# Residual graph network: two attention layers, gated relations, and recurrent propagation

A Trainium2 kernel in Tile, and a series of changes to it. Each change is traced through the code, then its result is given.

The kernel keeps all node features in `X` and the adjacency in `A`, as 16 groups of four 128-row tiles with two 64-node graphs in each tile. In the first phase `alternate` interleaves two generators, layer 0 of group g and layer 1 of group g - 1. TensorE multiplies and transposes into PSUM, VectorE and ScalarE evacuate and apply the softmax, and GpSimd adds the residual into `X`. A flag computed from the largest adjacency value then chooses `all_relations` or `loop_relation` at run time, and the last phase runs three gated recurrent steps per group and stores the result. Each phase opens its own pools and closes them at its end, while `const` stays allocated throughout. The printed code sets no semaphores: data dependencies and the release of pool slots, both tracked from the traced accesses, order the engines.

## The inputs

The reference program's inputs, by name, type and shape:

~~~text
x: float32 [128, 64, 256]
adj: int32 [128, 64, 64]
nodemask: float32 [128, 64]
L0_gnn_W: float32 [256, 256]
L0_gnn_a_src: float32 [4, 64]
L0_gnn_a_dst: float32 [4, 64]
L1_gnn_W: float32 [256, 256]
L1_gnn_a: float32 [512, 1]
L2_gnn_W_fwd: float32 [256, 256]
L2_gnn_W_bwd: float32 [256, 256]
L2_gnn_W_loop: float32 [256, 256]
L2_gnn_Wg_fwd: float32 [256, 256]
L2_gnn_Wg_bwd: float32 [256, 256]
L2_gnn_Wg_loop: float32 [256, 256]
L2_gnn_b_fwd: float32 [39, 256]
L2_gnn_b_bwd: float32 [39, 256]
L2_gnn_b_loop: float32 [1, 256]
L2_gnn_bg_fwd: float32 [39, 256]
L2_gnn_bg_bwd: float32 [39, 256]
L2_gnn_bg_loop: float32 [1, 256]
L3_gnn_weight: float32 [3, 256, 256]
L3_gnn_w_ih: float32 [768, 256]
L3_gnn_w_hh: float32 [768, 256]
L3_gnn_b_ih: float32 [768]
L3_gnn_b_hh: float32 [768]
~~~

## The kernel

This version passes the check below.

~~~python
from contextlib import ExitStack
import concourse.bass as bass
import concourse.tile as tile
from concourse import mybir
from concourse._compat import with_exitstack
from concourse.masks import make_identity
F32 = mybir.dt.float32
I32 = mybir.dt.int32
AF = mybir.ActivationFunctionType
ALU = mybir.AluOpType
AX = mybir.AxisListType
PSUM = bass.MemoryType.PSUM
P = 128
N = 64
D = 256
K = D // P
G = 4
T = G * P
H, F = 4, 64
NEG0 = -1000000000.0
NEG1 = -9000000000000000.0
ALPHA = 0.2
EPS = 1e-5
NREL = 39
RC = 5
LAYERS = 3
def rows(ap, p=P):
    return ap.rearrange("(k p) f -> p k f", p=p)
def over_partitions(ap, n):
    return bass.AP(tensor=ap.tensor, offset=ap.offset, ap=[[0, P], [1, n]])
def alternate(jobs):
    ended = object()
    while jobs:
        jobs = [j for j in jobs if next(j, ended) is not ended]
@with_exitstack
def kernel_body(
    ctx: ExitStack,
    tc: tile.TileContext,
    x: bass.AP,
    adj: bass.AP,
    W0: bass.AP,
    a_src: bass.AP,
    a_dst: bass.AP,
    W1: bass.AP,
    a1: bass.AP,
    W_fwd: bass.AP,
    W_bwd: bass.AP,
    W_loop: bass.AP,
    Wg_fwd: bass.AP,
    Wg_bwd: bass.AP,
    Wg_loop: bass.AP,
    b_fwd: bass.AP,
    b_bwd: bass.AP,
    b_loop: bass.AP,
    bg_fwd: bass.AP,
    bg_bwd: bass.AP,
    bg_loop: bass.AP,
    weight: bass.AP,
    w_ih: bass.AP,
    w_hh: bass.AP,
    b_ih: bass.AP,
    b_hh: bass.AP,
    out: bass.AP,
):
    nc = tc.nc
    B = x.shape[0]
    NP = B * N // P
    NG = NP // G
    xr = x.rearrange("b n d -> (b n) d").rearrange("(t q) d -> q t d", q=P)
    ar = adj.rearrange("b n m -> (b n) m").rearrange("(t q) m -> q t m", q=P)
    outr = out.rearrange("b n d -> (b n) d").rearrange("(t q) d -> q t d", q=P)
    const = ctx.enter_context(tc.tile_pool(name="const", bufs=1))
    X = const.tile([P, NP, D], F32, name="X")
    A = const.tile([P, NP, N], I32, name="A")
    def load_group(g):
        s = slice(g * G, (g + 1) * G)
        nc.sync.dma_start(A[:, s, :], ar[:, s, :])
        nc.sync.dma_start(X[:, s, :], xr[:, s, :])
    w0e = const.tile([P, K, D + 2 * H], F32, name="w0e")
    w1e = const.tile([P, K, D + 2], F32, name="w1e")
    nc.scalar.dma_start(w0e[:, :, :D], rows(W0))
    load_group(0)
    nc.scalar.dma_start(w1e[:, :, :D], rows(W1))
    ident = const.tile([P, P], F32, name="ident")
    make_identity(nc, ident)
    same = const.tile([P, P], F32, name="same")
    nc.vector.memset(same, 0.0)
    diag = const.tile([P, N], F32, name="diag")
    for s in range(2):
        h = slice(s * N, (s + 1) * N)
        nc.vector.memset(same[h, h], 1.0)
        nc.vector.tensor_copy(diag[h, :], ident[h, h])
    neg0 = const.tile([P, 1], F32, name="neg0")
    nc.vector.memset(neg0, NEG0)
    neg1 = const.tile([P, 1], F32, name="neg1")
    nc.vector.memset(neg1, NEG1)
    mhalf = const.tile([P, G], F32, name="mhalf")
    nc.vector.memset(mhalf, -0.5)
    amax = const.tile([P, NG], F32, name="amax")
    flag = const.tile([1, 1], I32, name="flag")
    wl = const.tile([P, K, 2 * D], F32, name="wl")
    bl = const.tile([P, 2, K], F32, name="bl")
    wc = const.tile([P, LAYERS, K, 3 * D], F32, name="wc")
    whh = const.tile([P, K, 3 * D], F32, name="whh")
    bi = const.tile([P, 6], F32, name="bi")
    bh = const.tile([P, 6], F32, name="bh")
    brz = const.tile([P, 4], F32, name="brz")
    def layernorm_T(work, psum, src, hT, natural=None):
        st = work.tile([P, G, 6], F32, name="st")
        mv = work.tile([P, G, 2], F32, name="mv")
        for p in range(G):
            nc.vector.bn_stats(st[:, p, :], src[:, p, :])
            nc.vector.bn_aggr(mv[:, p, :], st[:, p, :])
        var = work.tile([P, G], F32, name="var")
        rstd = work.tile([P, G], F32, name="rstd")
        nc.vector.tensor_scalar(var, mv[:, :, 1], EPS, None, op0=ALU.add)
        nc.gpsimd.tensor_tensor(rstd, var, mhalf, ALU.pow)
        hn = work.tile([P, G, D], F32, name="hn")
        for p in range(G):
            nc.vector.tensor_scalar(
                hn[:, p, :], src[:, p, :], mv[:, p, 0:1], rstd[:, p : p + 1],
                op0=ALU.subtract, op1=ALU.mult,
            )
        for k in range(K):
            pt = psum.tile([P, T], F32, name="tp")
            for p in range(G):
                nc.tensor.transpose(pt[:, p * P : (p + 1) * P], hn[:, p, k * P : (k + 1) * P], ident)
            nc.scalar.activation(hT[:, k, :], pt, AF.Relu)
        if natural is not None:
            nc.vector.tensor_scalar(natural, hn, 0.0, None, op0=ALU.max)
    def transpose_blocks(psum, dst, src, rblocks):
        for k in range(K):
            for r0 in range(0, rblocks, 4):
                n = min(4, rblocks - r0)
                pt = psum.tile([P, T], F32, name="tp")
                for r in range(n):
                    nc.tensor.transpose(pt[:, r * P : (r + 1) * P], src[:, r0 + r, k * P : (k + 1) * P], ident)
                nc.vector.tensor_copy(dst[:, k, r0 * P : (r0 + n) * P], pt[:, : n * P])
    def relational_weights(work, psum, w, W, Wg):
        wn = work.tile([P, K, D], F32, name="wn")
        gn = work.tile([P, K, D], F32, name="gn")
        nc.scalar.dma_start(wn, rows(W))
        nc.scalar.dma_start(gn, rows(Wg))
        gT = work.tile([P, K, D], F32, name="gT")
        transpose_blocks(psum, gT, gn, K)
        transpose_blocks(psum, w[:, :, :D], wn, K)
        for f in range(K):
            pm = psum.tile([P, 512], F32, name="mm")
            for k in range(K):
                nc.tensor.matmul(
                    pm[:, :D], wn[:, k, f * P : (f + 1) * P], gT[:, k, :], start=(k == 0), stop=(k == K - 1)
                )
            nc.vector.tensor_copy(w[:, f, D:], pm[:, :D])
    with ExitStack() as s1:
        work = s1.enter_context(tc.tile_pool(name="att", bufs=2))
        once = s1.enter_context(tc.tile_pool(name="att1", bufs=1))
        psum = s1.enter_context(tc.tile_pool(name="att_ps", bufs=2, space=PSUM))
        for w, heads, pieces in ((w0e, H, (a_src, a_dst)), (w1e, 1, (a1[:D], a1[D:]))):
            for i, a in enumerate(pieces):
                ab = once.tile([P, D], F32, name="ab")
                nc.scalar.dma_start(ab, over_partitions(a, D))
                wa = once.tile([P, K, D], F32, name="wa")
                nc.vector.tensor_tensor(wa, w[:, :, :D], ab[:, None, :].to_broadcast([P, K, D]), ALU.mult)
                nc.vector.tensor_reduce(
                    w[:, :, D + i * heads : D + (i + 1) * heads],
                    wa.rearrange("p k (h f) -> p k h f", h=heads), AX.X, ALU.add,
                )
        EB = []
        for i in range(2):
            e = once.tile([P, G * H, P], F32, name=f"eb{i}")
            nc.gpsimd.memset(e, 0.0)
            EB.append(e)
        def attention(g, heads, we, neg):
            fo = D // heads
            gh = G * heads
            s = slice(g * G, (g + 1) * G)
            src = X[:, s, :]
            hT = work.tile([P, K, T], F32, name="hT")
            layernorm_T(work, psum, src, hT)
            yield
            wh = work.tile([P, G, D + H], F32, name="wh")
            wv = wh[:, :, : D + heads].rearrange("p g (h f) -> p g h f", h=heads)
            nc.gpsimd.memset(wv[:, :, :, fo:], 1.0)
            es = work.tile([P, G, 2 * H], F32, name="es")
            for p in range(G):
                pm = psum.tile([P, 512], F32, name="mm")
                for k in range(K):
                    nc.tensor.matmul(
                        pm[:, : D + 2 * heads], hT[:, k, p * P : (p + 1) * P], we[:, k, :],
                        start=(k == 0), stop=(k == K - 1),
                    )
                nc.scalar.copy(wv[:, p, :, :fo], pm[:, :D].rearrange("p (h f) -> p h f", h=heads))
                nc.vector.tensor_copy(es[:, p, : 2 * heads], pm[:, D : D + 2 * heads])
            yield
            dg = work.tile([P, G * H, N], F32, name="dg", tag="tmp")
            dgv = dg[:, :gh, :].rearrange("p (g h) j -> p g h j", g=G)
            nc.gpsimd.tensor_tensor(
                dgv,
                diag[:, None, None, :].to_broadcast([P, G, heads, N]),
                es[:, :, heads : 2 * heads, None].to_broadcast([P, G, heads, N]),
                ALU.mult,
            )
            pe = psum.tile([P, G * H, N], F32, name="pe", bufs=1)
            step = 512 // N
            for c in range(0, gh, step):
                n = min(step, gh - c)
                nc.tensor.matmul(pe[:, c : c + n, :], same, dg[:, c : c + n, :], start=True, stop=True)
            yield
            t = work.tile([P, G * H, N], F32, name="t")
            tv = t[:, :gh, :]
            t4 = tv.rearrange("p (g h) j -> p g h j", g=G)
            nc.vector.tensor_tensor(
                t4,
                pe[:, :gh, :].rearrange("p (g h) j -> p g h j", g=G),
                es[:, :, :heads, None].to_broadcast([P, G, heads, N]),
                ALU.add,
            )
            nc.vector.scalar_tensor_tensor(tv, tv, ALPHA, tv, op0=ALU.mult, op1=ALU.max)
            off = work.tile([P, G, N], I32, name="off")
            nc.vector.tensor_scalar(off, A[:, s, :], 0.0, None, op0=ALU.is_le)
            nc.vector.copy_predicated(
                t4,
                off[:, :, None, :].to_broadcast([P, G, heads, N]),
                neg[:, :, None, None].to_broadcast([P, G, heads, N]),
            )
            mx = work.tile([P, G * H], F32, name="mx")
            nc.vector.tensor_reduce(mx[:, :gh], tv, AX.X, ALU.max)
            nc.vector.tensor_tensor(tv, tv, mx[:, :gh, None].to_broadcast([P, gh, N]), ALU.subtract)
            eb = EB[g % 2]
            for half in range(2):
                b = slice(half * N, (half + 1) * N)
                nc.scalar.activation(eb[b, :gh, b], tv[b], AF.Exp)
            yield
            o = work.tile([P, G, heads, fo], F32, name="o")
            pt = None
            for p in range(G):
                if heads == H or p == 0:
                    pt = psum.tile([P, T], F32, name="tp")
                    ec = work.tile([P, 4, P], F32, name="ec")
                    first = p * heads
                    for h in range(4):
                        nc.tensor.transpose(pt[:, h * P : (h + 1) * P], eb[:, first + h, :], ident)
                    nc.vector.tensor_copy(ec, pt.rearrange("p (h i) -> p h i", h=4))
                po = psum.tile([P, 512], F32, name="mm2")
                pv = po[:, : D + heads].rearrange("p (h f) -> p h f", h=heads)
                for h in range(heads):
                    nc.tensor.matmul(
                        pv[:, h, :], ec[:, p * heads + h - first, :], wv[:, p, h, :], start=True, stop=True
                    )
                rec = work.tile([P, H], F32, name="rec")
                nc.vector.reciprocal(rec[:, :heads], pv[:, :, fo])
                nc.vector.tensor_tensor(
                    o[:, p], pv[:, :, :fo], rec[:, :heads, None].to_broadcast([P, heads, fo]), ALU.mult
                )
            yield
            of = o.rearrange("p g h f -> p g (h f)")
            em = work.tile([P, G, D], F32, name="em", tag="tmp")
            nc.vector.tensor_scalar(em, of, 0.0, None, op0=ALU.min)
            nc.scalar.activation(em, em, AF.Exp)
            nc.vector.scalar_tensor_tensor(em, em, -1.0, of, op0=ALU.add, op1=ALU.max)
            nc.gpsimd.tensor_tensor(src, src, em, ALU.add)
        def later_weights():
            relational_weights(once, psum, wl, W_loop, Wg_loop)
            ihn = once.tile([P, 6, D], F32, name="ihn")
            nc.scalar.dma_start(ihn, rows(w_ih))
            ihT = once.tile([P, K, 3 * D], F32, name="ihT")
            transpose_blocks(psum, ihT, ihn, 6)
            hhn = once.tile([P, 6, D], F32, name="ihn")
            nc.scalar.dma_start(hhn, rows(w_hh))
            transpose_blocks(psum, whh, hhn, 6)
            for i in range(LAYERS):
                wn = once.tile([P, K, D], F32, name="wn")
                nc.scalar.dma_start(wn, rows(weight[i]))
                wT = once.tile([P, K, D], F32, name="gT")
                transpose_blocks(psum, wT, wn, K)
                for f in range(K):
                    for c0, c1 in ((0, 512), (512, 3 * D)):
                        pm = psum.tile([P, 512], F32, name="mm")
                        for k in range(K):
                            nc.tensor.matmul(
                                pm[:, : c1 - c0], wT[:, k, f * P : (f + 1) * P], ihT[:, k, c0:c1],
                                start=(k == 0), stop=(k == K - 1),
                            )
                        nc.vector.tensor_copy(wc[:, i, f, c0:c1], pm[:, : c1 - c0])
            with nc.allow_non_contiguous_dma(reason="biases onto partitions"):
                nc.scalar.dma_start(bl[:, 0, :], b_loop.rearrange("o (c p) -> p (o c)", p=P))
                nc.scalar.dma_start(bl[:, 1, :], bg_loop.rearrange("o (c p) -> p (o c)", p=P))
                nc.scalar.dma_start(bi, b_ih.rearrange("(c p) -> p c", p=P))
                nc.scalar.dma_start(bh, b_hh.rearrange("(c p) -> p c", p=P))
            nc.vector.tensor_tensor(brz, bi[:, :4], bh[:, :4], ALU.add)
        for g in range(NG + 1):
            jobs = []
            if g + 1 < NG:
                load_group(g + 1)
            if g < NG:
                nc.vector.tensor_reduce(amax[:, g : g + 1], A[:, g * G : (g + 1) * G, :], AX.XY, ALU.max)
                jobs.append(attention(g, H, w0e, neg0))
            if g > 0:
                jobs.append(attention(g - 1, 1, w1e, neg1))
            alternate(jobs)
            if g == 0:
                later_weights()
        am = once.tile([P, 1], F32, name="am")
        nc.vector.tensor_reduce(am, amax, AX.X, ALU.max)
        pt = psum.tile([P, T], F32, name="tp")
        nc.tensor.transpose(pt[:1, :P], am, ident)
        amr = once.tile([1, 1], F32, name="amr")
        nc.vector.tensor_reduce(amr, pt[:1, :P], AX.X, ALU.max)
        nc.vector.tensor_scalar(flag, amr, 2.0, None, op0=ALU.is_ge)
    def block_diagonal(dst, src, scalar, op):
        for half in range(2):
            b = slice(half * N, (half + 1) * N)
            nc.vector.tensor_scalar(dst[b, :, b], src[b], scalar, None, op0=op)
    def all_relations():
        with ExitStack() as s2:
            keep = s2.enter_context(tc.tile_pool(name="rel1", bufs=1))
            work = s2.enter_context(tc.tile_pool(name="rel", bufs=2))
            psum = s2.enter_context(tc.tile_pool(name="rel_ps", bufs=2, space=PSUM))
            wf = keep.tile([P, K, 2 * D], F32, name="wf")
            wb = keep.tile([P, K, 2 * D], F32, name="wb")
            relational_weights(keep, psum, wf, W_fwd, Wg_fwd)
            relational_weights(keep, psum, wb, W_bwd, Wg_bwd)
            rel = keep.tile([P, NREL + 1], F32, name="rel")
            nc.gpsimd.iota(rel, pattern=[[1, NREL + 1]], base=1, channel_multiplier=0,
                           allow_small_or_imprecise_dtypes=True)
            AB = keep.tile([P, G, P], F32, name="AB")
            nc.vector.memset(AB, 0.0)
            chunks = [(wl, b_loop, bg_loop, False, 0, 0, 1)]
            for w, b, bg, turned in ((wf, b_fwd, bg_fwd, True), (wb, b_bwd, bg_bwd, False)):
                for r in range(0, NREL, RC):
                    chunks.append((w, b, bg, turned, 1, r, min(RC, NREL - r)))
            with tc.For_i(0, NP, G) as p0:
                xg = X[:, bass.ds(p0, G), :]
                hT = work.tile([P, K, T], F32, name="hT", bufs=1)
                layernorm_T(work, psum, xg, hT)
                block_diagonal(AB, A[:, bass.ds(p0, G), :], 0.0, ALU.add)
                ABT = work.tile([P, G, P], F32, name="ABT", bufs=1)
                pt = psum.tile([P, T], F32, name="tp")
                for p in range(G):
                    nc.tensor.transpose(pt[:, p * P : (p + 1) * P], AB[:, p, :], ident)
                nc.vector.tensor_copy(ABT, pt.rearrange("p (g i) -> p g i", g=G))
                acc = [psum.tile([P, 512], F32, name=f"acc{p}", bufs=1) for p in range(G)]
                last_w, hg = None, None
                for c, (w, b, bg, turned, first, r, n) in enumerate(chunks):
                    if w is not last_w:
                        last_w = w
                        hg = work.tile([P, G, 2, D], F32, name="hg")
                        for p in range(G):
                            pm = psum.tile([P, 512], F32, name="mm")
                            for k in range(K):
                                nc.tensor.matmul(
                                    pm, hT[:, k, p * P : (p + 1) * P], w[:, k, :],
                                    start=(k == 0), stop=(k == K - 1),
                                )
                            nc.scalar.copy(hg[:, p], pm.rearrange("p (s d) -> p s d", s=2))
                    bt = work.tile([P, RC, D], F32, name="bt")
                    gt = work.tile([P, RC, D], F32, name="gt")
                    nc.sync.dma_start(bt[:, :n, :], over_partitions(b[r : r + n], n * D))
                    nc.scalar.dma_start(gt[:, :n, :], over_partitions(bg[r : r + n], n * D))
                    for p in range(G):
                        sg = work.tile([P, RC, D], F32, name="sg")
                        nc.gpsimd.tensor_tensor(
                            sg[:, :n, :], gt[:, :n, :], hg[:, p, 1:2, :].to_broadcast([P, n, D]), ALU.add
                        )
                        nc.scalar.activation(sg[:, :n, :], sg[:, :n, :], AF.Sigmoid)
                        v = work.tile([P, RC, D], F32, name="v")
                        nc.vector.tensor_tensor(
                            v[:, :n, :], bt[:, :n, :], hg[:, p, 0:1, :].to_broadcast([P, n, D]), ALU.add
                        )
                        nc.vector.tensor_tensor(v[:, :n, :], v[:, :n, :], sg[:, :n, :], ALU.mult)
                        oh = work.tile([P, RC, P], F32, name="oh")
                        edges = ABT if turned else AB
                        nc.vector.tensor_tensor(
                            oh[:, :n, :],
                            edges[:, p : p + 1, :].to_broadcast([P, n, P]),
                            rel[:, first + r : first + r + n, None].to_broadcast([P, n, P]),
                            ALU.is_equal,
                        )
                        for i in range(n):
                            nc.tensor.matmul(
                                acc[p][:, :D], oh[:, i, :], v[:, i, :],
                                start=(c == 0 and i == 0), stop=(c == len(chunks) - 1 and i == n - 1),
                            )
                for p in range(G):
                    xp = X[:, bass.ds(p0 + p, 1), :].rearrange("p o d -> p (o d)")
                    nc.vector.scalar_tensor_tensor(xp, acc[p][:, :D], 0.0, xp, op0=ALU.max, op1=ALU.add)
    def loop_relation():
        with ExitStack() as s2:
            keep = s2.enter_context(tc.tile_pool(name="loop1", bufs=1))
            work = s2.enter_context(tc.tile_pool(name="loop", bufs=2))
            psum = s2.enter_context(tc.tile_pool(name="loop_ps", bufs=2, space=PSUM))
            OH = []
            for i in range(2):
                t = keep.tile([P, G, P], F32, name=f"oh{i}")
                nc.gpsimd.memset(t, 0.0)
                OH.append(t)
            for g in range(NG):
                s = slice(g * G, (g + 1) * G)
                hT = work.tile([P, K, T], F32, name="hT")
                layernorm_T(work, psum, X[:, s, :], hT)
                oh = OH[g % 2]
                block_diagonal(oh, A[:, s, :], 1.0, ALU.is_equal)
                vT = work.tile([P, K, T], F32, name="vT")
                for c in range(K):
                    pgh = []
                    for part in range(2):
                        pm = psum.tile([P, T], F32, name="mm")
                        col = part * D + c * P
                        for k in range(K):
                            nc.tensor.matmul(
                                pm, wl[:, k, col : col + P], hT[:, k, :], start=(k == 0), stop=(k == K - 1)
                            )
                        pgh.append(pm)
                    sg = work.tile([P, T], F32, name="sg")
                    nc.scalar.activation(sg, pgh[1], AF.Sigmoid, bias=bl[:, 1, c : c + 1])
                    nc.vector.scalar_tensor_tensor(
                        vT[:, c, :], pgh[0], bl[:, 0, c : c + 1], sg, op0=ALU.add, op1=ALU.mult
                    )
                v = work.tile([P, G, D], F32, name="v")
                for q in range(G // 2):
                    pt = psum.tile([P, 2, D], F32, name="tp")
                    po = psum.tile([P, 2, D], F32, name="mm2")
                    ps = slice(2 * q, 2 * q + 2)
                    for i in range(2):
                        p = 2 * q + i
                        for c in range(K):
                            nc.tensor.transpose(
                                pt[:, i, c * P : (c + 1) * P], vT[:, c, p * P : (p + 1) * P], ident
                            )
                    nc.scalar.copy(v[:, ps, :], pt)
                    for i in range(2):
                        p = 2 * q + i
                        nc.tensor.matmul(po[:, i, :], oh[:, p, :], v[:, p, :], start=True, stop=True)
                    xs = X[:, g * G + 2 * q : g * G + 2 * q + 2, :]
                    nc.vector.scalar_tensor_tensor(xs, po, 0.0, xs, op0=ALU.max, op1=ALU.add)
    above = nc.values_load(flag[0:1, 0:1], min_val=0, max_val=1)
    with tc.If(above > 0) as branch:
        all_relations()
    with branch.Else():
        loop_relation()
    with ExitStack() as s3:
        keep = s3.enter_context(tc.tile_pool(name="gru1", bufs=1))
        work = s3.enter_context(tc.tile_pool(name="gru", bufs=2))
        psum = s3.enter_context(tc.tile_pool(name="gru_ps", bufs=2, space=PSUM))
        ABD = []
        for i in range(2):
            t = keep.tile([P, G, P], F32, name=f"abd{i}")
            nc.gpsimd.memset(t, 0.0)
            ABD.append(t)
        for g in range(NG):
            s = slice(g * G, (g + 1) * G)
            hT = work.tile([P, K, T], F32, name="hT")
            hnat = work.tile([P, G, D], F32, name="hnat")
            layernorm_T(work, psum, X[:, s, :], hT, natural=hnat)
            abd = ABD[g % 2]
            block_diagonal(abd, A[:, s, :], 0.0, ALU.not_equal)
            for i in range(LAYERS):
                aT = work.tile([P, K, T], F32, name="aT")
                for c in range(K):
                    pa = psum.tile([P, T], F32, name="tp")
                    for p in range(G):
                        nc.tensor.matmul(
                            pa[:, p * P : (p + 1) * P], hnat[:, p, c * P : (c + 1) * P], abd[:, p, :],
                            start=True, stop=True,
                        )
                    nc.vector.tensor_copy(aT[:, c, :], pa)
                def gate(name, chunk, terms):
                    pg = psum.tile([P, T], F32, name=name)
                    ops = [(w[:, k, chunk * P : (chunk + 1) * P], m[:, k, :]) for w, m in terms for k in range(K)]
                    for j, (l, r) in enumerate(ops):
                        nc.tensor.matmul(pg, l, r, start=(j == 0), stop=(j == len(ops) - 1))
                    return pg
                into, own = (wc[:, i], aT), (whh, hT)
                hnew = work.tile([P, K, T], F32, name="hT")
                for c in range(K):
                    pr = gate("rz", c, (own, into))
                    ph = gate("nn", 4 + c, (own,))
                    pi = gate("nn", 4 + c, (into,))
                    pz = gate("rz", 2 + c, (own, into))
                    r = work.tile([P, T], F32, name="r")
                    nc.scalar.activation(r, pr, AF.Sigmoid, bias=brz[:, c : c + 1])
                    t = work.tile([P, T], F32, name="t")
                    nc.vector.scalar_tensor_tensor(t, ph, bh[:, 4 + c : 5 + c], r, op0=ALU.add, op1=ALU.mult)
                    nc.vector.tensor_tensor(t, t, pi, ALU.add)
                    nt = work.tile([P, T], F32, name="nt")
                    nc.scalar.activation(nt, t, AF.Tanh, bias=bi[:, 4 + c : 5 + c])
                    z = work.tile([P, T], F32, name="z")
                    nc.scalar.activation(z, pz, AF.Sigmoid, bias=brz[:, 2 + c : 3 + c])
                    d = work.tile([P, T], F32, name="d")
                    nc.gpsimd.tensor_tensor(d, hT[:, c, :], nt, ALU.subtract)
                    nc.gpsimd.tensor_tensor(d, d, z, ALU.mult)
                    nc.vector.tensor_tensor(hnew[:, c, :], nt, d, ALU.add)
                hT = hnew
                last = i == LAYERS - 1
                hnat = work.tile([P, G, D], F32, name="hnat")
                for q in range(G // 2):
                    pt = psum.tile([P, 2, D], F32, name="ht")
                    ps = slice(2 * q, 2 * q + 2)
                    for j in range(2):
                        p = 2 * q + j
                        for c in range(K):
                            nc.tensor.transpose(
                                pt[:, j, c * P : (c + 1) * P], hT[:, c, p * P : (p + 1) * P], ident
                            )
                    if last:
                        xs = X[:, g * G + 2 * q : g * G + 2 * q + 2, :]
                        nc.vector.tensor_tensor(hnat[:, ps, :], pt, xs, ALU.add)
                    else:
                        nc.vector.tensor_copy(hnat[:, ps, :], pt)
                if last:
                    nc.sync.dma_start(outr[:, s, :], hnat)
_INS = [
    "x", "adj", "L0_gnn_W", "L0_gnn_a_src", "L0_gnn_a_dst", "L1_gnn_W", "L1_gnn_a",
    "L2_gnn_W_fwd", "L2_gnn_W_bwd", "L2_gnn_W_loop", "L2_gnn_Wg_fwd", "L2_gnn_Wg_bwd", "L2_gnn_Wg_loop",
    "L2_gnn_b_fwd", "L2_gnn_b_bwd", "L2_gnn_b_loop", "L2_gnn_bg_fwd", "L2_gnn_bg_bwd", "L2_gnn_bg_loop",
    "L3_gnn_weight", "L3_gnn_w_ih", "L3_gnn_w_hh", "L3_gnn_b_ih", "L3_gnn_b_hh",
]
_OUTS = [((128, 64, 256), "float32")]
def kernel(**inputs):
    import numpy as _np
    import concourse.bacc as _bacc
    import concourse.tile as _tile
    from concourse import mybir as _mybir
    from concourse.bass_utils import run_bass_kernel_spmd as _run
    nc = _bacc.Bacc("TRN2", target_bir_lowering=False, num_devices=1)
    arrays, args = {}, []
    for name in _INS:
        a = _np.ascontiguousarray(inputs[name])
        arrays[f"in_{name}_dram"] = a
        args.append(nc.dram_tensor(f"in_{name}_dram", a.shape, _mybir.dt.from_np(a.dtype), kind="ExternalInput").ap())
    for i, (shape, dtype) in enumerate(_OUTS):
        dt = _mybir.dt.from_np(_np.dtype(dtype))
        args.append(nc.dram_tensor(f"out_{i}_dram", shape, dt, kind="ExternalOutput").ap())
    with _tile.TileContext(nc) as tc:
        kernel_body(tc, *args)
    r = _run(nc, [arrays], core_ids=[0])
    got = tuple(r.results[0][f"out_{i}_dram"] for i in range(len(_OUTS)))
    return got[0]
~~~

## The check

Each version is built for the chip and then run in the instruction-level simulator with its race detector on. The run must end, and the outputs must be finite and agree with the reference within bounds. A version can fail by a data race (a PSUM bank conflict among them), a semaphore race, a deadlock, NaN or inf, wrong values, a read of memory that it has not written, or a refusal by the build. The simulator fills memory that was never written with NaN and refuses most reads of bytes that still belong to an earlier tile. Tile gives a tile its slot at its first write; tiles of one tag take their slots in the order in which the code first writes them, while other ready work may be reordered; a deadlock over slots is found when the kernel is built.

## Change 1, to the kernel above

~~~diff
--- before.py
+++ after.py
@@ -22,7 +22,7 @@
 ALPHA = 0.2
 EPS = 1e-5
 NREL = 39
-RC = 5
+RC = 6
 LAYERS = 3
 def rows(ap, p=P):
     return ap.rearrange("(k p) f -> p k f", p=p)
~~~

The change raises RC from 5 to 6, so all_relations handles up to six relations per chunk and its tiles bt, gt, sg, v and oh grow with it. Two things are to be checked: whether the last chunk of each direction, with n = min(RC, NREL - r), still covers exactly the remaining relations, and whether the pools const, rel1 and rel together fit in one SBUF partition.

`chunks` steps through `range(0, NREL, RC)`, so `r` takes 0, 6, 12, 18, 24, 30 and 36. Six chunks have n = 6 and the last has `min(6, 39 - 36)` = 3, which makes 39 per direction. With `first` = 1 the last chunk reads columns 37 to 39 of the 40 in `rel`. Coverage is exact.

`const` takes 116,384 bytes of a partition, with `X` at 65,536, `wc` at 18,432 and `A` at 16,384. `rel1` adds 16,544 for `wf`, `wb`, `wn`, `gn`, `gT`, `rel` and `AB`. In the pool `rel` the layernorm tiles take 2 × 4,288, `hT` 4,096, `ABT` 2,048 and `hg` 2 × 8,192, together 31,104. `bt`, `gt`, `sg` and `v` are now 6 × 1,024 each and `oh` 6 × 512; two slots of each make 55,296. The pool needs 86,400.

The three pools need 219,328 bytes. The Trainium skill's page "SBUF — State Buffer" leaves about 208 KiB, or 212,992. The pool `rel`, opened last, cannot be placed and the build stops.

Verdict: the build refuses it.

Result: the version was refused by the build.

~~~text
ValueError: Not enough space for pool "rel" with 84.375 kb per partition, max_allocated=0 in MemoryType.SB. There was 78.03125 kb per partition left
  Pool allocated at kernel.py:317
  line 535, in kernel: kernel_body(tc, *args)
~~~

## Change 2, to the kernel above

~~~diff
--- before.py
+++ after.py
@@ -157,9 +157,9 @@
         psum = s1.enter_context(tc.tile_pool(name="att_ps", bufs=2, space=PSUM))
         for w, heads, pieces in ((w0e, H, (a_src, a_dst)), (w1e, 1, (a1[:D], a1[D:]))):
             for i, a in enumerate(pieces):
-                ab = once.tile([P, D], F32, name="ab")
+                ab = once.tile([P, D], F32, name="ab", bufs=2)
                 nc.scalar.dma_start(ab, over_partitions(a, D))
-                wa = once.tile([P, K, D], F32, name="wa")
+                wa = once.tile([P, K, D], F32, name="wa", bufs=2)
                 nc.vector.tensor_tensor(wa, w[:, :, :D], ab[:, None, :].to_broadcast([P, K, D]), ALU.mult)
                 nc.vector.tensor_reduce(
                     w[:, :, D + i * heads : D + (i + 1) * heads],
~~~

The change gives ab and wa two slots each in the pool att1, where each had one. Two things are to be checked: whether the pools const, att and att1 together fit in the usable bytes of an SBUF partition, and whether each tensor_reduce into the last columns of w0e or w1e reads the wa built from its own piece.

`att` has `bufs=2`. One slot of every tag holds 4,288 bytes of layernorm tiles, 4,096 each for `hT`, `tmp`, `t` and `o`, 4,160 for `wh`, 2,048 for `ec`, 1,024 for `off` and 224 for `es`, `mx` and `rec`. That is 28,128, or 56,256 for two. `const` holds 116,384. `att1` holds `eb0` and `eb1` at 8,192 each, `ihn` and `ihT` at 6,144 each, `wn`, `gn` and `gT` at 2,048 each, `am` and `amr` padded to 32 each, and now 2 × 1,024 for `ab` and 2 × 2,048 for `wa`: 41,024.

The sum is 213,664 bytes. The Trainium skill's page "SBUF — State Buffer" gives 224 KiB less 16 KiB of descriptor scratch, 212,992. `att1`, opened after the other two, does not fit, and the build is refused.

In each of the four rounds `tensor_tensor` writes the `wa` object that the same round's `tensor_reduce` reads, into its own columns from `D + i * heads`. The pairing is right, but the pool's size decides.

Verdict: the build refuses it.

Result: the version was refused by the build.

~~~text
ValueError: Not enough space for pool "att1" with 40.0625 kb per partition, max_allocated=0 in MemoryType.SB. There was 39.25 kb per partition left
  Pool allocated at kernel.py:156
  line 535, in kernel: kernel_body(tc, *args)
~~~

## Change 3, to the kernel above

~~~diff
--- before.py
+++ after.py
@@ -28,10 +28,6 @@
     return ap.rearrange("(k p) f -> p k f", p=p)
 def over_partitions(ap, n):
     return bass.AP(tensor=ap.tensor, offset=ap.offset, ap=[[0, P], [1, n]])
-def alternate(jobs):
-    ended = object()
-    while jobs:
-        jobs = [j for j in jobs if next(j, ended) is not ended]
 @with_exitstack
 def kernel_body(
     ctx: ExitStack,
@@ -170,14 +166,13 @@
             e = once.tile([P, G * H, P], F32, name=f"eb{i}")
             nc.gpsimd.memset(e, 0.0)
             EB.append(e)
-        def attention(g, heads, we, neg):
+        def attention(g, layer, heads, we, neg):
             fo = D // heads
             gh = G * heads
             s = slice(g * G, (g + 1) * G)
             src = X[:, s, :]
             hT = work.tile([P, K, T], F32, name="hT")
             layernorm_T(work, psum, src, hT)
-            yield
             wh = work.tile([P, G, D + H], F32, name="wh")
             wv = wh[:, :, : D + heads].rearrange("p g (h f) -> p g h f", h=heads)
             nc.gpsimd.memset(wv[:, :, :, fo:], 1.0)
@@ -191,7 +186,6 @@
                     )
                 nc.scalar.copy(wv[:, p, :, :fo], pm[:, :D].rearrange("p (h f) -> p h f", h=heads))
                 nc.vector.tensor_copy(es[:, p, : 2 * heads], pm[:, D : D + 2 * heads])
-            yield
             dg = work.tile([P, G * H, N], F32, name="dg", tag="tmp")
             dgv = dg[:, :gh, :].rearrange("p (g h) j -> p g h j", g=G)
             nc.gpsimd.tensor_tensor(
@@ -205,7 +199,6 @@
             for c in range(0, gh, step):
                 n = min(step, gh - c)
                 nc.tensor.matmul(pe[:, c : c + n, :], same, dg[:, c : c + n, :], start=True, stop=True)
-            yield
             t = work.tile([P, G * H, N], F32, name="t")
             tv = t[:, :gh, :]
             t4 = tv.rearrange("p (g h) j -> p g h j", g=G)
@@ -230,7 +223,6 @@
             for half in range(2):
                 b = slice(half * N, (half + 1) * N)
                 nc.scalar.activation(eb[b, :gh, b], tv[b], AF.Exp)
-            yield
             o = work.tile([P, G, heads, fo], F32, name="o")
             pt = None
             for p in range(G):
@@ -252,7 +244,6 @@
                 nc.vector.tensor_tensor(
                     o[:, p], pv[:, :, :fo], rec[:, :heads, None].to_broadcast([P, heads, fo]), ALU.mult
                 )
-            yield
             of = o.rearrange("p g h f -> p g (h f)")
             em = work.tile([P, G, D], F32, name="em", tag="tmp")
             nc.vector.tensor_scalar(em, of, 0.0, None, op0=ALU.min)
@@ -288,16 +279,12 @@
                 nc.scalar.dma_start(bi, b_ih.rearrange("(c p) -> p c", p=P))
                 nc.scalar.dma_start(bh, b_hh.rearrange("(c p) -> p c", p=P))
             nc.vector.tensor_tensor(brz, bi[:, :4], bh[:, :4], ALU.add)
-        for g in range(NG + 1):
-            jobs = []
+        for g in range(NG):
             if g + 1 < NG:
                 load_group(g + 1)
-            if g < NG:
-                nc.vector.tensor_reduce(amax[:, g : g + 1], A[:, g * G : (g + 1) * G, :], AX.XY, ALU.max)
-                jobs.append(attention(g, H, w0e, neg0))
-            if g > 0:
-                jobs.append(attention(g - 1, 1, w1e, neg1))
-            alternate(jobs)
+            nc.vector.tensor_reduce(amax[:, g : g + 1], A[:, g * G : (g + 1) * G, :], AX.XY, ALU.max)
+            attention(g, 0, H, w0e, neg0)
+            attention(g, 1, 1, w1e, neg1)
             if g == 0:
                 later_weights()
         am = once.tile([P, 1], F32, name="am")
~~~

The change removes alternate and every yield in attention, adds a layer argument, and calls both layers of a group one after the other. Two things are to be checked: whether each plain call of attention runs its whole body, and whether EB[g % 2], now used by both layers of a group, holds the right exponentials and zeros whenever it is transposed.

The diff deletes all five `yield` statements of `attention`, and none remains in its body. It is therefore an ordinary function, and a call traces everything from `layernorm_T` to `nc.gpsimd.tensor_tensor(src, src, em, ALU.add)`. The loop makes 32 calls, layer 0 and then layer 1 for each of 16 groups. Layer 1 reads the `X` slice that layer 0's final add writes, so the tracked dependency orders them. The argument `layer` is not read.

`EB[g % 2]` is zeroed once, and both layers write only `eb[b, :gh, b]`, the two 64 × 64 diagonal blocks. The off-diagonal zeros survive every use. Layer 0 writes blocks 0 to 15 and transposes each of them, four per `p`. Layer 1 writes blocks 0 to 3 and transposes exactly those, once, at `p == 0`; layer 0's leftovers in blocks 4 to 15 are not read.

Layer 1's `AF.Exp` overwrites blocks that layer 0's transposes read, so it waits for them as a tracked write after read. Group g + 2 rewrites all 16 diagonals before it transposes them.

Verdict: it passes the check.

Result: the version passed the check.

## Change 4, on top of change 3

~~~diff
--- before.py
+++ after.py
@@ -173,6 +173,7 @@
             src = X[:, s, :]
             hT = work.tile([P, K, T], F32, name="hT")
             layernorm_T(work, psum, src, hT)
+            yield
             wh = work.tile([P, G, D + H], F32, name="wh")
             wv = wh[:, :, : D + heads].rearrange("p g (h f) -> p g h f", h=heads)
             nc.gpsimd.memset(wv[:, :, :, fo:], 1.0)
~~~

The change inserts a yield in attention between layernorm_T and the allocation of wh. Two things are to be checked: whether hT keeps its slot and its contents from layernorm_T until the matmuls into pm read it, and whether the loop over g carries each call of attention through to its final update of src.

`hT` is written by `layernorm_T` and read by the matmuls into `pm` on the far side of the new `yield`. Both uses name the same local tile, and its tag has two slots in `att`, so a pause between them would leave the slot held. That holds only if the body is executed.

The single `yield` makes `attention` a generator function. In the version it starts from, the loop has plain statements, `attention(g, 0, H, w0e, neg0)` and `attention(g, 1, 1, w1e, neg1)`. Each now builds a generator object and drops it. `alternate` is gone and no line calls `next`, so all 32 generators stop before their first statement; not even their `layernorm_T` call is traced.

The add into `src` is never issued, and `X` keeps the rows that `load_group` brought in. The relation phase then works on the raw input `x`, and the recurrent phase on what that leaves in `X`. `A`, the `EB` tiles and the later weights are still filled, so nothing unwritten is read and the output is finite. It lacks both attention layers, and the values are wrong.

Verdict: it gives wrong values.

Result: the version gave wrong values.

~~~text
output 0 (128, 64, 256): relative error 6.174e-01 (under 2e-2 is asked for); farthest at (72, 10, 177): 0.957775890827179 for 7.474514484405518
~~~

## Change 5, on top of change 3

~~~diff
--- before.py
+++ after.py
@@ -245,7 +245,7 @@
                     o[:, p], pv[:, :, :fo], rec[:, :heads, None].to_broadcast([P, heads, fo]), ALU.mult
                 )
             of = o.rearrange("p g h f -> p g (h f)")
-            em = work.tile([P, G, D], F32, name="em", tag="tmp")
+            em = work.tile([P, G, D], F32, name="em")
             nc.vector.tensor_scalar(em, of, 0.0, None, op0=ALU.min)
             nc.scalar.activation(em, em, AF.Exp)
             nc.vector.scalar_tensor_tensor(em, em, -1.0, of, op0=ALU.add, op1=ALU.max)
~~~

The change drops tag="tmp" from em, so em takes slots under its own name and dg alone keeps the tag tmp. Two things are to be checked: whether each em slot is released by its last reader before a later attention call writes it, and whether the pools const, att and att1 together fit in an SBUF partition.

`em` is first written by the `tensor_scalar` with `ALU.min`, rewritten in place by `AF.Exp` and `scalar_tensor_tensor`, and last read by `nc.gpsimd.tensor_tensor(src, src, em, ALU.add)`. Calls follow one another, and under its own name `em` has two slots. The third call's first write waits for the first call's add, which depends on nothing later. The slots rotate without a circle.

Without the shared tag, `tmp` still needs 2 × 4,096 bytes for `dg`, and `em` needs a further 2 × 4,096. One slot of every `att` tag rises from 28,128 to 32,224 bytes, so the pool needs 64,448. `const` holds 116,384. `att1` holds `ab`, `wa`, `eb0`, `eb1`, `wn`, `gn`, `gT`, `ihn`, `ihT`, `am` and `amr`: 37,952.

Together that is 218,784 bytes. The Trainium skill's page "SBUF — State Buffer" leaves about 208 KiB of a partition, 212,992. After `const` and `att` at most 32,160 remain for `att1`, which cannot be placed. The build refuses the kernel.

Verdict: the build refuses it.

Result: the version was refused by the build.

~~~text
ValueError: Not enough space for pool "att1" with 37.0625 kb per partition, max_allocated=0 in MemoryType.SB. There was 31.25 kb per partition left
  Pool allocated at kernel.py:152
  line 522, in kernel: kernel_body(tc, *args)
~~~

## Change 6, to the kernel above

~~~diff
--- before.py
+++ after.py
@@ -177,7 +177,6 @@
             src = X[:, s, :]
             hT = work.tile([P, K, T], F32, name="hT")
             layernorm_T(work, psum, src, hT)
-            yield
             wh = work.tile([P, G, D + H], F32, name="wh")
             wv = wh[:, :, : D + heads].rearrange("p g (h f) -> p g h f", h=heads)
             nc.gpsimd.memset(wv[:, :, :, fo:], 1.0)
@@ -191,7 +190,6 @@
                     )
                 nc.scalar.copy(wv[:, p, :, :fo], pm[:, :D].rearrange("p (h f) -> p h f", h=heads))
                 nc.vector.tensor_copy(es[:, p, : 2 * heads], pm[:, D : D + 2 * heads])
-            yield
             dg = work.tile([P, G * H, N], F32, name="dg", tag="tmp")
             dgv = dg[:, :gh, :].rearrange("p (g h) j -> p g h j", g=G)
             nc.gpsimd.tensor_tensor(
~~~

The change removes the first two yields of attention, so one turn now runs from layernorm_T through the matmuls into pe. Two things are to be checked: whether the single slot of pe can be released by the first job's read before the second job's write needs it, and whether the first writes under tag tmp, dg and em of both jobs, come in an order two slots can serve.

`pe` has `bufs=1`. Call layer 0's job A and layer 1's job B. A's first turn ends with its matmuls into `pe`; B's first turn then reaches its own matmul into `pe` and waits for A's slot. The release needs A's `tensor_tensor` into `t4`, traced at the start of A's second turn. That read needs A's `pe`, A's `es` and a slot of `t`, none of which depends on B's `pe`. VectorE's work in B's first turn does not need B's `pe`, and the TensorE work that it needs, B's transposes and `pm` matmuls, precedes B's `pe` matmuls. The wait ends.

First writes under `tmp` come as A's `dg`, B's `dg`, A's `em`, B's `em`. A's `em` takes the slot that A's `pe` matmuls free by reading `dg`, and B's `em` takes the one that B's matmuls free. The next group's two `dg` take the slots that the GpSimd adds into `src` release. Two slots serve this order.

`wh` is live from the first turn to the third in both jobs: two tiles, two slots. Three yields remain, so `alternate` finishes each job on its fourth `next`.

Verdict: it passes the check.

Result: the version passed the check.

## Change 7, on top of change 6

~~~diff
--- before.py
+++ after.py
@@ -177,6 +177,7 @@
             src = X[:, s, :]
             hT = work.tile([P, K, T], F32, name="hT")
             layernorm_T(work, psum, src, hT)
+            yield
             wh = work.tile([P, G, D + H], F32, name="wh")
             wv = wh[:, :, : D + heads].rearrange("p g (h f) -> p g h f", h=heads)
             nc.gpsimd.memset(wv[:, :, :, fo:], 1.0)
@@ -190,7 +191,7 @@
                     )
                 nc.scalar.copy(wv[:, p, :, :fo], pm[:, :D].rearrange("p (h f) -> p h f", h=heads))
                 nc.vector.tensor_copy(es[:, p, : 2 * heads], pm[:, D : D + 2 * heads])
-            dg = work.tile([P, G * H, N], F32, name="dg", tag="tmp")
+            dg = work.tile([P, G * H, N], F32, name="dg")
             dgv = dg[:, :gh, :].rearrange("p (g h) j -> p g h j", g=G)
             nc.gpsimd.tensor_tensor(
                 dgv,
~~~

The change restores the yield after layernorm_T and drops tag="tmp" from dg, so dg takes slots under its own name and em alone keeps the tag tmp. Two things are to be checked: whether the two slots of hT serve both alternating jobs across the restored pause, and whether the pools const, att and att1 together fit in an SBUF partition.

`hT` has two slots in `att`. With the pause restored, the first job writes its `hT` in turn one, the second job writes its own in turn one, and each reads its own in turn two through the matmuls into `pm`. Two tiles are live and two slots hold them. The next group's `hT` takes a slot that `pm` matmuls traced earlier release, so the rotation works.

`dg` is [P, 16, 64] in fp32, 4,096 bytes, and `em` is [P, 4, 256], also 4,096. In the version it starts from they share `tmp`, two slots of 4,096. Now `dg` has two slots of its own beside the two of `tmp`. One slot of every `att` tag sums to 32,224 bytes, so the pool takes 64,448.

`const` takes 116,384 bytes and `att1` 37,952, of which `eb0` and `eb1` are 16,384 and `ihn` and `ihT` 12,288. The total is 218,784, while a partition has about 208 KiB, 212,992, beside the descriptor scratch. `att1` is opened last and finds at most 32,160 bytes, too few. The build stops there.

Verdict: the build refuses it.

Result: the version was refused by the build.

~~~text
ValueError: Not enough space for pool "att1" with 37.0625 kb per partition, max_allocated=0 in MemoryType.SB. There was 31.25 kb per partition left
  Pool allocated at kernel.py:156
  line 534, in kernel: kernel_body(tc, *args)
~~~
